# A change to a kernel

A Trainium2 kernel in raw Bass. Each change is traced through the code before it is run; then its result is given, and at the end why.

## The inputs

From the reference program:

~~~python
kernel_name = 'mk_gnn_ffn_d2_gnn_r16_ad7b88'
~~~

The reference program's inputs, by name, type and shape:

~~~text
x: float32 [6250, 256]
src: int32 [100000]
dst: int32 [100000]
edge_weight: float32 [100000]
L0_gnn_W: float32 [256, 256]
L0_gnn_bias: float32 [256]
L0_gnn_gamma: float32 [256]
L0_gnn_beta: float32 [256]
L0_ffn_attention_mask: float32 [8, 1, 1, 256]
L0_ffn_wr: float32 [256, 1]
L0_ffn_br: float32 [1]
L0_ffn_w1: float32 [256, 1024]
L0_ffn_b1: float32 [1024]
L0_ffn_w2: float32 [1024, 256]
L0_ffn_b2: float32 [256]
L1_gnn_W1: float32 [256, 256]
L1_gnn_b1: float32 [256]
L1_gnn_W2: float32 [256, 256]
L1_gnn_b2: float32 [256]
L1_gnn_eps: float32 [1]
L1_gnn_offset: float32 [256]
L1_gnn_scale: float32 [256]
L1_ffn_Wr: float32 [256, 8]
L1_ffn_br: float32 [8]
L1_ffn_ln_g: float32 [8, 256]
L1_ffn_ln_b: float32 [8, 256]
L1_ffn_W1: float32 [8, 256, 1024]
L1_ffn_b1: float32 [8, 1024]
L1_ffn_W2: float32 [8, 1024, 256]
L1_ffn_b2: float32 [8, 256]
~~~

## The kernel

This version passes the check below. Parts that the changes do not touch are left out, as marked.

~~~python
from contextlib import ExitStack, contextmanager
import concourse.bass as bass
from concourse import mybir
ALU = mybir.AluOpType
ACT = mybir.ActivationFunctionType
AX = mybir.AxisListType
F32 = mybir.dt.float32
I32 = mybir.dt.int32
U32 = mybir.dt.uint32
F32R = mybir.dt.float32r
BF16 = mybir.dt.bfloat16
P = 128
# ... lines 13 to 18 left out
EP = 125
EJ = E // EP
GC = 20
NG = EJ // GC
EG = 5
BLK = 6 * GC
NBLK = -(-EJ // BLK)
RUN = 8
TP, TB = 50, 25
RUNS_D = -(-(GC * EP + NT * (RUN - 1)) // (RUN * P))
SLOT_C = RUNS_D * RUN
BIG = 8192
CHUNKS = -(-(E + NT * (RUN - 1)) // P)
SLOTS = CHUNKS + NT - 1
TRASH = P * CHUNKS
RECORDS = TRASH + RUNS_D * P * RUN
# ... lines 35 to 43 left out
NE = 8
# ... lines 45 to 52 left out
assert EP * EJ == E and NG * GC == EJ and RUNS_D * RUN * P < BIG and CHUNKS % GSEM == 0 and SLOTS % GB == 0 and RING % GSEM == 0 and NT % GROUP == 0 and GROUPS % 2 == 1
LN_EPS = 1e-5
assert E + NT * (RUN - 1) <= NT * GB * P and CHUNKS <= NT * GB and NT - 1 < RING
assert STEPS - 1 >= NT and GB * (STEPS - 1) >= (GB + 1) * (NT - 1)
assert RUN == 8 and P == 128 and RUNS_D <= 4 and NG <= P and NG % EG == 0 and NT <= TP == 2 * TB and NBLK <= 7 and BLK <= P
# ... lines 58 to 75 left out
def build(nc, x, src, dst, edge_weight, g0_w, g0_bias, g0_gamma, g0_beta, f0_wr_in, f0_br, f0_w1, f0_b1_in, f0_w2, f0_b2_in,
          g1_w1, g1_b1, g1_w2, g1_b2, g1_eps, g1_offset, g1_scale, m_wr, m_br, m_g, m_b, m_w1, m_b1, m_w2, m_b2, out):
    dram = lambda name, shape, dt=F32: nc.dram_tensor(name, shape, dt, kind="Internal").ap()
# ... lines 79 to 89 left out
    with ctx:
        def sem(name):
            return ctx.enter_context(nc.semaphore(name))
        def sb(name, shape, dt=F32, at=None):
            return (at or ctx).enter_context(nc.sbuf_tensor(name, shape, dt))
        s = Steps(nc.vector, sem("vector_step"))
        dma_open = sem("indirect_dma_open")
        psum = ctx.enter_context(nc.psum_tensor("psum", [P, 8, BANK], F32))
        X = sb("X", [P, NT + 1, D])
        ident = sb("ident", [P, P])
        columns = sb("columns", [P, P])
        before = sb("before", [P, P])
# ... lines 102 to 146 left out
            steps(dve.tensor_tensor(spread, of[:, :, 1], of[:, :, 4], ALU.subtract))
            steps(dve.scalar_tensor_tensor(spread, spread, 0.25, spread, ALU.mult, ALU.mult))
            steps(dve.tensor_tensor(var, of[:, :, 2], of[:, :, 5], ALU.add))
            steps(dve.scalar_tensor_tensor(var, var, 1.0 / D, spread, ALU.mult, ALU.add))
        def row_moments(dve, steps):
            moments_of(dve, steps, slice(0, NT))
        var_ready, root_ready = sem("var_ready"), sem("root_ready")
        def row_rstd(dve, steps, eps, n):
            dve.tensor_scalar(rstd[:], moments[:, :, 1], eps, None, ALU.add).then_inc(var_ready, 1)
            dve.wait_ge(root_ready, n)
            steps(dve.reciprocal(rstd[:], rstd[:]))
        def row_root(act, n):
            act.wait_ge(var_ready, n)
            act.activation(rstd[:], rstd[:], ACT.Sqrt).then_inc(root_ready, 1)
        def normalise_tile(dve, to, rows, t):
            return dve.tensor_scalar(to, row(rows, t), moments[:, bass.ds(t, 1), 0], rstd[:, bass.ds(t, 1)],
                                     ALU.subtract, ALU.mult)
# ... lines 164 to 169 stand in the diff
            chunk_hot = at_early("chunk_hot", [P, 2, SLOTS], F32, 4 * SLOTS)
            rows = at_early("rows", [P, 7, 2 * P], F32, 6 * SLOTS)
            field_ints = at_early("field_ints", [P, 2, 4 * P], I32, 6 * SLOTS + 14 * P)
            src_i = here("src_i", [P, EJ], I32)
            dst_i = here("dst_i", [P, EJ], I32)
            fields = here("fields", [P, 2, EJ])
            code, w_e = fields[:, 0, :], fields[:, 1, :]
            tile_b = here("tile_b", [P, EJ], BF16)
            tile_i = code.bitcast(I32)
            hot = here("hot", [P, TP, EJ], BF16)
            in_group = here("in_group", [P, EJ])
            group_of = here("group_of", [P, NBLK, NG])
            earlier = here("earlier", [P, BLK])
            ranker, ranker_f = here("ranker", [P, P], BF16), here("ranker_f", [P, P])
            ones_b = here("ones_b", [P, 1], BF16)
            off_edges = here("off_edges", [P, 1])
            col_total = here("col_total", [P, NBLK, TP])
# ... lines 187 to 198 left out
            slot_columns = here("slot_columns", [P, 6, SLOT_COLUMNS])
            slot_rank, slot_tile_f, ring_no, slot_lo, slot_hi, slot_row = (slot_columns[:, f, :] for f in range(6))
            chunk_of_slot = here("chunk_of_slot", [P, SLOT_COLUMNS])
            slot_rows = here("slot_rows", [3 * SLOT_COLUMNS, P], I32)
            shift = here("shift", [P, NT + 1])
            edges = here("edges", [P, 2 * (NT + 1)])
            spread = here("spread", [P, EG, 2 * (NT + 1)])
            slot_no = here("slot_no", [P, SLOT_COLUMNS])
            run_no = here("run_no", [P, RUNS_D])
            over = here("over", [P, EJ])
            passed = over[:, 0:SLOT_COLUMNS * NT].rearrange("p (k t) -> p k t", t=NT)
            passed_of = over[:, SLOT_COLUMNS * NT:2 * SLOT_COLUMNS * NT].rearrange("p (k t) -> p k t", t=NT)
            ring_start = here("ring_start", [P, CHUNKS // RING])
            moved = here("moved", [P, EG, RUNS_D])
            place = here("place", [P, NG, RUNS_D], I32)
            slot_i, row_i, high_i, column_i = (here(w, [P, 2, GC], I32) for w in ("slot_i", "row_i", "high_i", "column_i"))
            to_row = here("to_row", [P, 2, GC, P])
# ... lines 216 to 222 stand in the diff
            minus_mean = here("minus_mean", [P, NT])
            small_i = value[:].rearrange("p u j f c -> p (u j f c)").bitcast(I32)[:, 0:2 * P + NBLK * NG]
            zero = to_row[:].rearrange("p u j q -> p (u j q)")
            words = 2 * RECORDS // P
            by_row = records.rearrange("(r f) -> r f", f=2)
            src_in, rest_in = sem("src_in"), sem("dst_and_weight_in")
            x_loaded = sem("x_loaded")
            pads_set = sem("pads_set")
            iota_done = sem("iota_done")
            zero_set = sem("zero_set")
            records_clear = sem("records_clear")
            consts_done, hot_done = sem("consts_done"), sem("hot_done")
            counts_made, counts_kept = sem("counts_made"), sem("counts_kept")
            COLUMN_TOTALS, SAME_GROUP, GROUP_TOTALS, SUMS_OVER_GROUPS, RANKED_TILES, FIRSTS, BASES = 1, 2, 3, 5, 7, 8, 9
            COLUMNS_KEPT, GROUPS_KEPT, RUNS_KNOWN = 1, 2, 3
            hi_kept, lo_kept, bases_moved = sem("base_hi_kept"), sem("base_lo_kept"), sem("bases_moved")
            map_ready, map_turned, map_kept = sem("map_ready"), sem("map_turned"), sem("map_kept")
            map_moved, map_in, bounds_spread = sem("map_moved"), sem("map_in"), sem("slot_bounds_spread")
            tiles_ordered = sem("tiles_ordered")
            RANKS_KNOWN, FIRSTS_KNOWN = 1, 2
            spread_ready, edges_spread, placed = sem("spread_ready"), sem("edges_spread"), sem("placed")
            ranked, slots_read = sem("ranked"), sem("slots_read")
            to_row_ready = sem("to_row_ready")
            permuted, across_kept, turned, rec_kept = (sem(w) for w in ("permuted", "across_kept", "records_turned", "rec_kept"))
# ... lines 247 to 253 stand in the diff
                return psum[0:TP, 4 + b // 4, b % 4 * BLK:b % 4 * BLK + columns_of(b)]
            def chunk_groups(k):
# ... lines 256 to 261 stand in the diff
            def tiles_in(g):
                first = max(0, g - XN_FROM) * XN_PER
                return range(first, min(NT, first + XN_PER)) if g >= XN_FROM else range(0)
            @block.sync
            def _(sp):
                sp.dma_start(src_i[0:EP, :], src.rearrange("(p j) -> p j", j=EJ)).then_inc(src_in, 16)
                sp.dma_start(dst_i[0:EP, :], dst.rearrange("(p j) -> p j", j=EJ)).then_inc(rest_in, 16)
                sp.dma_start(w_e[0:EP], edge_weight.rearrange("(p j) -> p j", j=EJ)).then_inc(rest_in, 16)
                sp.wait_ge(pads_set, 1)
                sp.dma_start(X[:, 0:NT - 1, :], by_node(x)).then_inc(x_loaded, 16)
                sp.dma_start(X[0:NLAST, NT - 1, :], x[(NT - 1) * P:N, :]).then_inc(x_loaded, 16)
                sp.wait_ge(zero_set, 1)
                sp.dma_start(records.rearrange("(q c) -> q c", q=P), zero[:, 0:words]).then_inc(records_clear, 16)
                sp.wait_ge(hi_kept, 2)
                sp.dma_start(hot[EP:EP + 1, :, :], base_hi[0:TP, :]).then_inc(bases_moved, 16)
                sp.wait_ge(lo_kept, 2)
                sp.dma_start(hot[EP + 1:EP + 2, :, :], base_lo[0:TP, :]).then_inc(bases_moved, 16)
                for t in range(NT):
                    sp.wait_ge(xn_ready, t + 1)
                    sp.dma_start(table[0][t * P:(t + 1) * P, :], xn[:, t % 4, :]).then_inc(stored[t % 4], 16)
                sp.wait_ge(map_kept, 1)
# ... lines 283 to 289 left out
                for u in range(2):
                    sp.wait_ge(scattered[u], 16 * RUNS_D * (NG // 2))
# ... lines 292 to 294 left out
            @block.gpsimd
            def _(pool):
                pool.memset(zero, 0.0).then_inc(zero_set, 1)
                pool.iota(small_i[:, 0:P], [[1, P]], base=0, channel_multiplier=0).then_inc(iota_done, 1)
                pool.iota(small_i[:, P:P + 1], [[0, 1]], base=0, channel_multiplier=1).then_inc(iota_done, 1)
                pool.iota(small_i[:, P + 8:P + 8 + SLOT_COLUMNS], [[P, SLOT_COLUMNS]], base=0, channel_multiplier=1).then_inc(iota_done, 1)
                pool.iota(small_i[:, P + 16:P + 16 + RUNS_D], [[P, RUNS_D]], base=0, channel_multiplier=1).then_inc(iota_done, 1)
                pool.iota(small_i[:, 2 * P:2 * P + NBLK * NG], [[-BLK, NBLK], [GC, NG]], base=0, channel_multiplier=-1).then_inc(iota_done, 1)
                pool.iota(tile_i, [[-1, EJ]], base=0, channel_multiplier=GC).then_inc(iota_done, 1)
                pool.wait_ge(records_clear, 16)
                def scatter(g):
                    if g % EG == 0:
                        pool.wait_ge(placed, g // EG + 1)
                    pool.wait_ge(rec_kept, g + 1)
                    if g >= 1:
                        pool.wait_ge(scattered[(g - 1) % 2], 16 * RUNS_D * ((g - 1) // 2 + 1))
                    pool.sem_inc(dma_open, 1)
# ... lines 312 to 318 stand in the diff
            def _(dve):
                dve.memset(X[:, NT - 1:NT + 1, :], 0.0).then_inc(pads_set, 1)
                dve.wait_ge(iota_done, 6)
                s(dve.tensor_copy(columns[:], small_i[:, 0:P]))
                s(dve.tensor_copy(part[:], small_i[:, P:P + 1]))
                s(dve.memset(ones_b[:], 1.0))
                s(dve.memset(hot[0:EP, NT:TP, :], 0.0))
                s(dve.tensor_copy(slot_no[:], small_i[:, P + 8:P + 8 + SLOT_COLUMNS]))
                s(dve.tensor_copy(run_no[:], small_i[:, P + 16:P + 16 + RUNS_D]))
                s(dve.tensor_scalar(ident[:], columns[:], part[:, 0:1], None, ALU.is_equal))
                s(dve.tensor_scalar(before[:], columns[:], part[:, 0:1], None, ALU.is_gt))
                s(dve.memset(ones[:], 1.0))
                s(dve.tensor_scalar(last_nodes[:], part[:], float(NLAST), None, ALU.is_lt))
                group_v = group_of[:].rearrange("p b g -> p (b g)")
                s(dve.tensor_copy(group_v, small_i[:, 2 * P:2 * P + NBLK * NG]))
                s(dve.tensor_scalar(over[:, 0:NBLK * NG], group_v, float(1 - GC), None, ALU.is_ge))
                s(dve.scalar_tensor_tensor(group_v, group_v, 0.0, over[:, 0:NBLK * NG],
                                           ALU.is_le, ALU.mult))
                s(dve.tensor_copy(in_group[0:NG, :], tile_i[0:NG, :]))
                s(dve.tensor_scalar(over[0:NG, :], in_group[0:NG, :], float(1 - GC), None, ALU.is_ge))
# ... lines 339 to 341 left out
                s(dve.scalar_tensor_tensor(ranker_f[:], ident[:], float(BIG), before[:], ALU.mult, ALU.add))
                s(dve.tensor_scalar(off_edges[:], part[:], float(EP), None, ALU.is_ge))
# ... lines 344 to 351 left out
                s(dve.tensor_scalar(tile_i[0:EP, :], src_i[0:EP, :], 7, None, ALU.logical_shift_right))
                s(dve.tensor_copy(tile_b[0:EP, :], tile_i[0:EP, :]))
                for t in range(NT):
                    dve.tensor_scalar(hot[0:EP, t, :], tile_b[0:EP, :], float(t), None, ALU.is_equal).then_inc(hot_done, 1)
# ... lines 356 to 362 left out
                s(dve.tensor_scalar(src_i[0:EP, :], src_i[0:EP, :], P - 1, None, ALU.bitwise_and))
                s(dve.scalar_tensor_tensor(code[0:EP, :], dst_i[0:EP, :], float(P), src_i[0:EP, :], ALU.mult, ALU.add))
# ... lines 365 to 373 left out
                s(dve.tensor_scalar(padded_i[0:NG, :], total[0:NG, 0:NT], float(RUN - 1), None, ALU.add))
# ... lines 375 to 378 left out
                dve.tensor_scalar(run_slot[0:NG, 0:NT], first_run[0:NG, :], float(RUN), None, ALU.mult).then_inc(counts_kept, 1)
                dve.wait_ge(counts_kept, RUNS_KNOWN)
                dve.wait_ge(counts_made, SUMS_OVER_GROUPS)
                s(dve.tensor_scalar(tile_size_wide[0:NT, :], psum[0:NT, 3, 64:64 + P], float(RUN - 1), None, ALU.add))
                s(dve.scalar_tensor_tensor(size_order[0:NT, :], psum[0:NT, 3, 0:NT], 64.0, columns[0:NT, 0:NT], ALU.mult, ALU.add))
                s(dve.scalar_tensor_tensor(own_order[0:NT, :], psum[0:NT, 3, 64:65], 64.0, part[0:NT, :], ALU.mult, ALU.add))
                s(dve.tensor_scalar(smaller[0:NT, :], size_order[0:NT, :], own_order[0:NT, 0:1], 0.0, ALU.is_lt, ALU.add,
                                    accum_out=rank[0:NT, :]))
                dve.tensor_scalar(rank_hot[0:NT, :], columns[0:NT, 0:NT], rank[0:NT, 0:1], None, ALU.is_equal).then_inc(tiles_ordered, 1)
                dve.wait_ge(tiles_ordered, RANKS_KNOWN)
                dve.wait_ge(counts_made, RANKED_TILES)
                s(dve.tensor_copy(size_of_rank[:, 0:NT], psum[:, 3, 192:192 + NT]))
                s(dve.tensor_copy(rank_tile_f[:, 0:NT], psum[:, 3, 256:256 + NT]))
                s(dve.tensor_tensor_scan(end_of_rank[:, 0:NT], ones[:, 0:NT], size_of_rank[:, 0:NT], 0.0, ALU.mult, ALU.add))
                s(dve.tensor_tensor(first_of_rank[:, 0:NT], end_of_rank[:, 0:NT], size_of_rank[:, 0:NT], ALU.subtract))
                s(dve.scalar_tensor_tensor(smaller[0:NT, :], rank_hot[0:NT, :], 1.0, first_of_rank[0:NT, 0:NT], ALU.mult, ALU.mult,
                                           accum_out=tile_first[0:NT, :]))
                dve.tensor_scalar(first_wide[0:NT, :], ident[0:NT, 0:NT], tile_first[0:NT, 0:1], None, ALU.mult).then_inc(tiles_ordered, 1)
                dve.wait_ge(hi_kept, 2)
                dve.wait_ge(counts_made, BASES)
# ... lines 399 to 404 stand in the diff
                s(dve.tensor_tensor(edges[0:NG, NT + 2:2 * NT + 2], shift[0:NG, 1:NT + 1], shift[0:NG, 0:NT], ALU.subtract))
                def spread_edges(k):
                    n = chunk_groups(k)
                    dve.tensor_tensor(spread[0:NG, 0:n, :], edges[0:NG, :].unsqueeze(1).to_broadcast([NG, n, 2 * (NT + 1)]),
                                      ident[0:NG, EG * k:EG * k + n].unsqueeze(2).to_broadcast([NG, n, 2 * (NT + 1)]),
                                      ALU.mult).then_inc(spread_ready, 1)
                def place_runs(k):
                    n = chunk_groups(k)
                    dve.wait_ge(edges_spread, k + 1)
                    of = psum[:, 7, 0:n * 2 * (NT + 1)].rearrange("p (g e) -> p g e", g=n)
                    four = [P, n, RUNS_D, NT + 1]
                    reached = over[:, 0:n * RUNS_D * (NT + 1)].rearrange("p (g d t) -> p g d t", g=n, d=RUNS_D)
                    s(dve.tensor_tensor(reached, of[:, :, 0:NT + 1].unsqueeze(2).to_broadcast(four),
                                        run_no[:].unsqueeze(1).unsqueeze(3).to_broadcast(four), ALU.is_le))
                    s(dve.tensor_tensor(reached, reached, of[:, :, NT + 1:2 * (NT + 1)].unsqueeze(2).to_broadcast(four), ALU.mult))
                    s(dve.tensor_reduce(moved[:, 0:n, :], reached, AX.X, ALU.add))
                    dve.scalar_tensor_tensor(place[:, EG * k:EG * k + n, :], run_no[:].unsqueeze(1).to_broadcast([P, n, RUNS_D]), float(RUN),
# ... lines 422 to 425 left out
                def order_slots():
                    s(dve.tensor_copy(end_i[:], end_of_rank[:, 0:NT]))
                    s(dve.tensor_scalar(end_i[:], end_i[:], 7, None, ALU.logical_shift_right))
                    s(dve.tensor_tensor(last_slot[:], end_i[:], columns[:, 0:NT], ALU.add))
# ... lines 430 to 435 left out
                    s(dve.tensor_tensor(passed, slot_no[:].unsqueeze(2).to_broadcast(wide), last_slot[:].unsqueeze(1).to_broadcast(wide), ALU.is_gt))
                    s(dve.tensor_reduce(slot_rank, passed, AX.X, ALU.add))
                    for f in range(3):
                        s(dve.tensor_tensor(passed_of, passed, rise[:, f, :].unsqueeze(1).to_broadcast(wide), ALU.mult))
# ... lines 440 to 448 left out
                    s(dve.tensor_scalar(ring_start[:], columns[:, 1:1 + rings], float(RING), None, ALU.mult))
                    s(dve.tensor_tensor(past_ring, chunk_of_slot[:].unsqueeze(2).to_broadcast([P, SLOT_COLUMNS, rings]),
                                        ring_start[:].unsqueeze(1).to_broadcast([P, SLOT_COLUMNS, rings]), ALU.is_ge))
# ... lines 452 to 454 left out
                    for h in range(2):
# ... lines 456 to 458 left out
                        s(dve.tensor_scalar(in_slot[:, of], lo, part[:, 0:1], None, ALU.is_le))
                        s(dve.scalar_tensor_tensor(in_slot[:, of], hi, part[:, 0:1], in_slot[:, of], ALU.is_gt, ALU.mult))
                        s(dve.tensor_scalar(chunk_hot[:, 0, of], first, part[:, 0:1], None, ALU.is_equal))
                        s(dve.tensor_scalar(chunk_hot[:, 1, of], first, float(P), part[:, 0:1], ALU.add, ALU.is_equal))
                def read_slots(g):
                    u = g % 2
                    dve.wait_ge(ranked, g + 1)
                    dve.tensor_reduce(slot_i[0:EP, u, :], psum[0:EP, 2 * u:2 * u + 2, 0:GC * TB].rearrange("p b (j t) -> p j b t", t=TB),
                                      AX.XY, ALU.max).then_inc(slots_read, 1)
                for g in range(NG):
                    u = g % 2
                    if u == 0:
                        read_slots(g)
                        read_slots(g + 1)
                        dve.wait_ge(slots_read, g + 2)
                        dve.tensor_scalar(row_i[0:EP], slot_i[0:EP], 3, P - 1, ALU.logical_shift_right, ALU.bitwise_and)
                        s(dve.tensor_scalar(high_i[0:EP], slot_i[0:EP], 7, 3 * RUN, ALU.logical_shift_right, ALU.bitwise_and))
# ... lines 476 to 482 stand in the diff
                                      to_column[0:EP, u, :, :].unsqueeze(1).to_broadcast([EP, 2, GC, SLOT_C]),
                                      fields[0:EP, :, g * GC:(g + 1) * GC].unsqueeze(3).to_broadcast([EP, 2, GC, SLOT_C]), ALU.mult)
                    for q in range(ROW_PIECES):
# ... lines 486 to 492 stand in the diff
                        place_runs(g // EG + 1)
                    if g == NT // STATS_PER - 1:
                        row_moments(dve, s)
                        dve.tensor_scalar(rstd[:], moments[:, :, 1], 1e-5, None, ALU.add).then_inc(var_ready, 1)
                    if g == NT // STATS_PER + 1:
                        dve.wait_ge(root_ready, 1)
                        s(dve.reciprocal(rstd[:], rstd[:]))
                        dve.scalar_tensor_tensor(minus_mean[:], moments[:, :, 0], -1.0, rstd[:], ALU.mult, ALU.mult).then_inc(scale_ready, 1)
                order_slots()
            @block.scalar
            def _(act):
                act.wait_ge(counts_made, BASES)
                act.copy(base_hi[0:TP, 0:4 * BLK], psum[0:TP, 4, 0:4 * BLK]).then_inc(hi_kept, 1)
                act.copy(base_hi[0:TP, 4 * BLK:EJ], psum[0:TP, 5, 0:EJ - 4 * BLK]).then_inc(hi_kept, 1)
                for g in range(NG):
# ... lines 508 to 517 stand in the diff
                        act.wait_ge(scale_ready, 1)
                    for t in tiles_in(g):
                        if t >= 4:
                            act.wait_ge(stored[t % 4], 16 * (t // 4))
                        act.activation(xn[:, t % 4, :], row(X, t), ACT.Identity, bias=minus_mean[:, t:t + 1],
                                       scale=rstd[:, t:t + 1]).then_inc(xn_ready, 1)
                act.wait_ge(map_turned, 1)
                act.copy(slot_rows[:], psum[0:3 * SLOT_COLUMNS, 7, 0:P]).then_inc(map_kept, 1)
            @block.tensor
            def _(pe):
                for t in range(NT):
                    pe.wait_ge(hot_done, t + 1)
                    for b in range(NBLK):
                        ins = pe.matmul(psum[0:columns_of(b), 0, b * 64 + t:b * 64 + t + 1], hot[0:EP, t, b * BLK:b * BLK + columns_of(b)],
                                        ones_b[0:EP, :], start=True, stop=True)
                ins.then_inc(counts_made, 1)
                pe.wait_ge(consts_done, 1)
                pe.matmul(psum[0:BLK, 1, 0:BLK], in_group[0:NG, 0:BLK], in_group[0:NG, 0:BLK], start=True, stop=True).then_inc(counts_made, 1)
# ... lines 536 to 551 left out
                    n = columns_of(b)
                    pe.matmul(base_bank(b), col_total[0:n, b, :], earlier[0:n, 0:n], start=True, stop=False)
                    ins = pe.matmul(base_bank(b), run_slot[0:NG, :], in_group[0:NG, b * BLK:b * BLK + n], start=False, stop=True)
                ins.then_inc(counts_made, 1)
                def edges_of(k):
                    n = chunk_groups(k)
                    pe.wait_ge(spread_ready, k + 1)
                    if k >= 1:
                        pe.wait_ge(placed, k)
                    pe.matmul(psum[:, 7, 0:n * 2 * (NT + 1)], ones[0:NG, :], spread[0:NG, 0:n, :].rearrange("p g e -> p (g e)"),
                              start=True, stop=True).then_inc(edges_spread, 1)
                def rank(g):
                    if g >= 2:
                        pe.wait_ge(slots_read, g - 1)
                    for b in range(2):
                        ins = pe.matmul(psum[:, 2 * (g % 2) + b, 0:GC * TB].rearrange("p (j t) -> p t j", t=TB), ranker[0:EP + 2, :],
                                        hot[0:EP + 2, b * TB:(b + 1) * TB, g * GC:(g + 1) * GC], start=True, stop=True)
# ... lines 569 to 577 stand in the diff
                rank(1)
                for g in range(NG):
                    u = g % 2
                    if u == 0 and g + 2 < NG:
# ... lines 582 to 588 stand in the diff
                        ins = pe.matmul(sums_of(u), value[0:EP, u, j, :, :].rearrange("p f c -> p (f c)"), to_row[0:EP, u, j, :],
                                        start=j == 0, stop=j == GC - 1)
                    ins.then_inc(permuted, 1)
                    if g % EG == 0 and g // EG + 1 < NG // EG:
                        edges_of(g // EG + 1)
                    if g >= 1:
                        turn(g - 1)
                turn(NG - 1)
                pe.wait_ge(map_ready, 1)
                pe.transpose(psum[0:3 * SLOT_COLUMNS, 7, 0:P], slot_columns[:, 0:3, :].rearrange("p f k -> p (f k)"), ident[:]).then_inc(map_turned, 1)
                for h in range(2):
                    for f in range(3):
                        to = bounds_of(f, h)
                        for k in range(4 * h, min(SLOT_COLUMNS, 4 * h + 4)):
                            n = min(P, SLOTS - k * P)
                            ins = pe.matmul(to[:, (k - 4 * h) * P:(k - 4 * h) * P + n], slot_columns[:, 3 + f, k:k + 1].to_broadcast([P, P]),
                                            ident[:, 0:n], start=True, stop=True)
                    ins.then_inc(bounds_spread, 1)
        A = sb("A", [P, 2 * UNITS, D], at=graph)
        complete = sb("complete", [1, STEPS], at=graph)
        finished = sb("finished", [1, STEPS + 1], at=graph)
        finish_tile = sb("finish_tile", [1, STEPS], I32, at=graph)
        def edge_fields(scope, name):
            return (sb(name + "source", [P, CHUNKS], I32, at=scope), sb(name + "local", [P, SLOTS], at=scope), sb(name + "weight", [P, SLOTS], at=scope))
        HB = HM // P
        norm_scope = ctx.enter_context(ExitStack())
        later_fields = -(-nc.sbuf_base // 32) * 32
        later_field = lambda name, columns, dt, before: nc.alloc_sbuf_tensor_at("e1_" + name, [P, columns], dt, offset=later_fields + 4 * before)
        later = (later_field("source", CHUNKS, I32, 0), later_field("local", SLOTS, F32, CHUNKS), later_field("weight", SLOTS, F32, CHUNKS + SLOTS))
        first_here = lambda what, shape, dt=F32: sb("f0_" + what, shape, dt, norm_scope)
        f0_first = first_here("w1", [P, KD * HB * P])
        f0_first_lo = nc.alloc_sbuf_tensor_at("f0_w1_lo", [P, KD * HB * P], F32R, offset=nc.sbuf_base - 4 * KD * HB * P)
        node_stats = sb("node_stats", [P, KD, NT + 1, 6], at=norm_scope)
# ... lines 622 to 628 left out
        class EdgeFields:
            def __init__(self, here):
                self.code_i, self.local_i = field_ints[:, 0, :], field_ints[:, 1, :]
                self.rows_in = [sem("rows_in0"), sem("rows_in1")]
                self.turned, self.slots_turned = sem("fields_turned"), sem("slots_turned")
# ... lines 634 to 649 left out
            def turn(self, pe):
                for b in range(7):
# ... lines 652 to 654 left out
                    ins = pe.transpose(psum[:, b // 4, b % 4 * P:b % 4 * P + n], rows[0:n, b, 0:2 * P:2], ident[0:n, 0:n])
                    if b in (3, 6):
                        ins.then_inc(self.turned, 1)
# ... lines 658 to 666 left out
            def make(self, dve):
                code_i, local_i = self.code_i, self.local_i
                for h, (start, end) in enumerate(self.halves(CHUNKS)):
                    dve.wait_ge(self.turned, h + 1)
# ... lines 671 to 687 left out
        class FinishedTile:
            def __init__(self, here, name):
                self.rows = here("rows", [P, D])
                self.staged, self.turned = sem(name + "staged"), sem(name + "tile_turned")
            def stage(self, act, k, t):
                wait(act, self.turned, k)
                act.copy(self.rows[:], row(A, t)).then_inc(self.staged, 1)
            def turn(self, pe, k, bank_free, times):
                wait(pe, bank_free, times)
                pe.wait_ge(self.staged, k + 1)
                for i in range(KD):
                    ins = pe.transpose(psum[:, 7, i * P:(i + 1) * P], self.rows[:, i * P:(i + 1) * P], ident[:])
                ins.then_inc(self.turned, 1)
        class NodeRows:
            def __init__(self, here):
# ... lines 703 to 706 left out
                self.xt_out, self.across, self.across_out = (sem("g0_" + w) for w in ("xt_out", "across", "across_out"))
# ... lines 708 to 712 left out
            def keep_turned(self, act, k):
                act.wait_ge(self.tile.turned, k + 1)
                act.copy(self.xt[:].rearrange("p k n -> p (k n)"), psum[:, 7, 0:D]).then_inc(self.xt_out, 1)
            def first_product(self, pe, k):
# ... lines 717 to 722 left out
                ins.then_inc(self.across, 1)
            def count(self, dve, k, t):
                dve.wait_ge(self.across, k + 1)
# ... lines 726 to 733 left out
            def keep_across(self, act, k, t):
                act.wait_ge(self.counted, k + 1)
                act.sem_inc(dma_open, 1)
                act.copy(row(A, t), psum[:, 7, D:2 * D]).then_inc(self.across_out, 1)
        class GraphTiles:
# ... lines 739 to 775 left out
            def keep_turned(self, act, k):
                act.wait_ge(self.tile.turned, k + 1)
                act.copy(self.xt[:].rearrange("p k n -> p (k n)"), psum[:, 7, 0:D]).then_inc(self.xt_out, 1)
# ... lines 779 to 854 left out
            def turn_normal(self, pe, k):
                pe.wait_ge(self.normal_ready, k + 1)
                wait(pe, self.normal_out, k)
                for i in range(KD):
                    ins = pe.transpose(psum[:, self.BANK_OF, i * P:(i + 1) * P], self.normal[:, i * P:(i + 1) * P], ident[:])
                ins.then_inc(self.normal_turned, 1)
            def keep_normal_turned(self, act, k):
                act.wait_ge(self.normal_turned, k + 1)
                wait(act, self.scored, k)
                act.copy(self.normal_t[:], psum[:, self.BANK_OF, 0:D]).then_inc(self.normal_out, 1)
# ... lines 865 to 885 left out
        def aggregate(rows, name, through_mlp, source, local, weight):
# ... lines 887 to 889 left out
            with ExitStack() as scope, nc.Block() as block:
                here = lambda what, shape, dt=F32: sb(name + what, shape, dt, scope)
# ... lines 892 to 951 left out
                def _(dve):
                    def make_routes(n, g):
                        for j in range(g * GSEM, (g + 1) * GSEM):
                            ins = dve.tensor_scalar(route[:, (n * GB + j) % (GB + GSEM), :], columns[:], local[:, n * GB + j:n * GB + j + 1],
                                                    weight[:, n * GB + j:n * GB + j + 1], ALU.is_equal, ALU.mult)
# ... lines 957 to 1012 left out
                def _(pe):
# ... lines 1014 to 1018 left out
                    for n in range(STEPS):
                        u = n % 2
                        for g in range(GROUPS_OF):
# ... lines 1022 to 1026 left out
                            _, at = nc.values_load_multi_w_load_instructions(
                                slot_ring[0:1, first:first + GSEM], engines=(mybir.EngineType.PE,), min_val=0, max_val=RING - 1,
                                skip_runtime_bounds_check_because="the ring's places are below its size")
                            for j in range(g * GSEM, (g + 1) * GSEM):
# ... lines 1031 to 1033 left out
                                ins = pe.matmul(sums_of(c), route[:, c % (GB + GSEM), :], row(got, at[j % GSEM]), start=True, stop=True)
# ... lines 1035 to 1114 left out
        assert f0_w1.shape[1] == HM
        token_scope = ctx.enter_context(ExitStack())
        with nc.Block() as block:
            here = lambda what, shape, dt=F32: sb("f0_" + what, shape, dt, token_scope)
# ... lines 1119 to 1147 left out
            normal, turned, kept = sem("ln1_normal"), sem("ln1_turned"), sem("ln1_kept")
# ... lines 1149 to 1170 left out
            class TopK:
                PRODUCTS = 12
                def __init__(self):
                    of = lambda what, shape, dt=F32: here("topk_" + what, shape, dt)
# ... lines 1175 to 1190 left out
                def search(self, dve, s):
# ... lines 1192 to 1203 left out
                    def find(keys, T, at):
                        wide = [P, DIGITS, NT]
                        for d in range(4):
                            unit = float(16 ** (3 - d))
                            s(dve.tensor_scalar(cand[:], columns[:, 1:1 + DIGITS], unit, T[:, 0:1], ALU.mult, ALU.add))
                            s(dve.tensor_tensor(self.reached[:], keys[:].unsqueeze(1).to_broadcast(wide),
                                                cand[:].unsqueeze(2).to_broadcast(wide), ALU.is_ge))
                            dve.tensor_reduce(hits[:], self.reached[:], AX.X, ALU.add).then_inc(counted, 1)
                            dve.wait_ge(counted_all, at + d + 1)
# ... lines 1213 to 1220 left out
                    s(dve.tensor_scalar(equal[:], hi[:], self.T_hi[:, 0:1], None, ALU.is_equal))
# ... lines 1222 to 1224 left out
                    s(dve.tensor_scalar(equal[:], lo[:], self.T_lo[:, 0:1], None, ALU.is_equal))
# ... lines 1226 to 1254 left out
            def _(pe):
                def turn_back(p):
                    pe.wait_ge(active, KD * (1 + -(-p // PER_STEP)))
                    wait(pe, summed, p - 1)
                    for j, t in enumerate(tiles_in(p)):
                        for k in range(KD):
                            ins = pe.transpose(psum[:, BACK[p % 2], j * D + k * P:j * D + (k + 1) * P], A[:, t, k * P:(k + 1) * P], ident[:])
                    ins.then_inc(back, 1)
                def turn(p):
                    pe.wait_ge(normal, tiles_in(p).stop)
                    wait(pe, kept, p)
                    for j in range(len(tiles_in(p))):
                        for k in range(KD):
                            ins = pe.transpose(psum[:, FORTH, j * D + k * P:j * D + (k + 1) * P], normal_of(p)[:, j, k * P:(k + 1) * P], ident[:])
                    ins.then_inc(turned, 1)
# ... lines 1270 to 1327 left out
            def _(act):
# ... lines 1329 to 1336 left out
                def keep_turned(p):
                    act.wait_ge(turned, p + 1)
                    act.copy(pair_of(A, p), psum[:, FORTH, 0:len(tiles_in(p)) * D].rearrange("p (j d) -> p j d", d=D)).then_inc(kept, 1)
                def round_x(m):
                    act.wait_ge(kept, m + 1)
                    wait(act, hid, HB * (m - 1))
                    act.copy(by_tile(xt_hi[:, m % 2, :, :]), unit_of(m)).then_inc(x_hi_ready, 1)
                def hidden(n, m):
                    wait(act, made, 2 * (m - 1))
                    for q in range(4):
# ... lines 1347 to 1354 left out
                        act.copy(ht_hi[:, m % 2, of], ht[:, of]).then_inc(h_hi, 1)
# ... lines 1356 to 1365 left out
                def keep_made(m):
                    act.wait_ge(x_ready, m + 1)
                    for j in range(2):
                        scale_rows(m, j)
                        act.wait_ge(made, 2 * m + (j + 1))
                        act.copy(A[:, 2 * m + j, :], psum[:, MADE + j, 0:D]).then_inc(made_out, 1)
                        for i in turns_behind(m, j):
                            keep_turned(i)
                act.copy(w1_hi[:], w1[:]).then_inc(high, 1)
# ... lines 1375 to 1384 left out
                act.copy(w2_hi[:], w2[:]).then_inc(high, 1)
                act.copy(b2_hi[:], b2[:]).then_inc(high, 1)
                act.copy(ones_r[:], ones[0:2, :]).then_inc(high, 1)
# ... lines 1388 to 1413 left out
            def _(dve):
# ... lines 1415 to 1456 left out
                def normalise(p):
                    wait(dve, turned, p - 1)
# ... lines 1459 to 1522 left out
        sb("later_fields", [P, -(-(later_fields - nc.sbuf_base) // 4) + CHUNKS + 2 * SLOTS], at=field_scope)
# ... lines 1524 to 1530 left out
        with ExitStack() as scope, nc.Block() as block:
            here = lambda what, shape, dt=F32: sb("e_" + what, shape, dt, scope)
            def loaded_and_low(what, shape):
                loaded = here(what, shape)
                offset = nc.sbuf_base - 4 * shape[1] * shape[2]
                return loaded, nc.alloc_sbuf_tensor_at("e_" + what + "_lo", shape, F32R, offset=offset)
# ... lines 1537 to 1551 left out
            def early(what, shape, dt=F32):
                size = 2 if dt is BF16 else 4
                for n in shape[1:]:
                    size *= n
                at, routing_at[0] = routing_at[0], routing_at[0] + (size + 31) // 32 * 32
                assert routing_at[0] <= inner_end
                return nc.alloc_sbuf_tensor_at("r_" + what, shape, dt, offset=at)
            C = 2 * NT
# ... lines 1560 to 1568 left out
            at = early("at", [P, C, NE])
# ... lines 1570 to 1588 left out
            turned, x_ready = sem("e_turned"), sem("e_x_ready")
# ... lines 1590 to 1595 left out
            def rounds(engine, start, work, loop=None):
                def at(n, u, left):
# ... lines 1598 to 1603 left out
                for n in range(start, 2):
                    work(at(n, n % 2, 4))
                with (loop or engine.Fori)(1, pairs + (PEELED - 2)) as i:
                    for u in range(2):
                        work(at(2 * i + u, u, 4))
                for r in range(4):
                    work(at(2 * pairs + (2 * PEELED - 4 + r), r % 2, 4 - r))
# ... lines 1611 to 1645 left out
            def _(pool):
# ... lines 1647 to 1671 left out
                pool.tensor_copy(columns_b[:], columns[:]).then_inc(prepared, 1)
# ... lines 1673 to 1679 left out
                wide = lambda of: of[:].unsqueeze(2).to_broadcast([P, NT, NE])
# ... lines 1681 to 1691 left out
            def _(pe):
                def work(part):
                    if part(2):
# ... lines 1695 to 1697 left out
                        for k in range(KD):
                            for j in range(2):
                                ins = pe.transpose(psum[:, 7 * u, k * MT + j * P:k * MT + (j + 1) * P],
                                                   rows[:, u, j, k * P:(k + 1) * P], ident[:])
                        ins.then_inc(turned, 1)
# ... lines 1703 to 1737 left out
                pe.matmul(psum[0:1, 7, 0:P], exp_f[:], ident[:], start=True, stop=True).then_inc(ranked, 1)
# ... lines 1739 to 1754 left out
            def _(dve):
# ... lines 1756 to 1758 left out
                def work(part):
# ... lines 1760 to 1773 left out
                    if part(2):
# ... lines 1775 to 1778 left out
                        dve.wait_ge(turned, m + 1)
                        wait(dve, hid, HB * (m - 1))
                        wait(dve, x_ready, m)
                        dve.tensor_copy(share_of[:, bass.ds(2 * m, 2)].unsqueeze(2), rows[:, u, :, D:D + NE][:, :, one])
# ... lines 1783 to 1802 left out
                numbers = columns[:, 0:NE].unsqueeze(1).to_broadcast([P, NT, NE])
                wide = lambda a: a.unsqueeze(2).to_broadcast([P, NT, NE])
                s(dve.tensor_tensor(logit[:], scores[:, 0:NT, :], router_bias[:].unsqueeze(1).to_broadcast([P, NT, NE]), ALU.add))
                def best(k, scores):
                    s(dve.tensor_reduce(top[:, :, k], scores[:], AX.X, ALU.max))
                    s(dve.tensor_tensor(picked[:], scores[:], wide(top[:, :, k]), ALU.is_equal))
                    s(dve.scalar_tensor_tensor(picked[:], picked[:], -float(NE), numbers, ALU.mult, ALU.add))
                    s(dve.tensor_reduce(pick[:], picked[:], AX.X, ALU.min))
                    s(dve.tensor_scalar(pick[:], pick[:], float(NE), None, ALU.add))
                    s(dve.tensor_tensor(hot[:, :, k, :], numbers, wide(pick[:]), ALU.is_equal))
# ... lines 1813 to 1836 left out
                for h in range(2):
                    s(dve.tensor_tensor(at[:, h * NT:(h + 1) * NT, :], psum[:, 1 + h, 0:NT * NE].rearrange("p (c e) -> p c e", e=NE),
                                        upto[:, :, h * NT:(h + 1) * NT].rearrange("p e c -> p c e"), ALU.add))
                s(dve.tensor_tensor(at[:], at[:], hot[:].rearrange("p t k e -> p (t k) e"), ALU.mult))
                s(dve.tensor_reduce(slot_f[:], at[:], AX.X, ALU.add))
# ... lines 1842 to 1844 left out
                def high_hots(g, u):
                    for c in range(2 * GROUP):
                        ins = dve.tensor_scalar(is_hi[:, u, c, :], columns_b[:, 0:SC], slot_hi[:, bass.ds(g * (2 * GROUP) + c, 1)], None, ALU.is_equal)
                    ins.then_inc(is_hi_ready, 1)
                def hots(g, u, again):
# ... lines 1850 to 1852 left out
                    for c in range(2 * GROUP):
                        ins = dve.tensor_scalar(is_lo[:, u, c, :], columns_b[:], slot_lo[:, bass.ds(g * (2 * GROUP) + c, 1)], None, ALU.is_equal)
# ... lines 1855 to 1873 left out
                for j in range(2):
                    half = lambda of: of.rearrange("p (c j) -> p c j", j=2)[:, :, j]
                    s(dve.tensor_scalar(half(pad[:]), half(psum[:, 5, 0:SC]), 0.0, past_end[:, j:j + 1], ALU.is_equal, ALU.mult))
# ... lines 1877 to 1881 left out
            def _(act):
# ... lines 1883 to 1886 left out
                def work(part):
                    if part(1):
# ... lines 1889 to 1891 left out
                        for q in range(4):
# ... lines 1893 to 1899 left out
                            act.copy(ht_hi[:, u, of], ht[:, of]).then_inc(h_hi, 1)
                    if part(2):
# ... lines 1902 to 1904 left out
                        act.copy(w1_hi[:, u, :], w1[:, u, :]).then_inc(w1_hi_ready, 1)
# ... lines 1906 to 1908 left out
                    if part(1):
# ... lines 1910 to 1912 left out
                        act.copy(w2_hi[:, u, :], w2[:, u, :]).then_inc(w2_hi_ready, 1)
# ... lines 1914 to 1930 left out
def kernel(x, src, dst, edge_weight, L0_gnn_W, L0_gnn_bias, L0_gnn_gamma, L0_gnn_beta, L0_ffn_attention_mask, L0_ffn_wr,
# ... lines 1932 to 1939 left out
    def weight_blocks(a):
        a = np.asarray(a)
        return a.reshape(NE, -1, P, a.shape[2]).transpose(0, 2, 1, 3)
# ... lines 1943 to 1954 left out
    args = {name: nc.dram_tensor("in_" + name, a.shape, mybir.dt.from_np(a.dtype), kind="ExternalInput").ap()
# ... lines 1956 to 1960 left out
~~~

## The check

Each version is built for the chip and then run in the instruction-level simulator with its race detector on. The run must end, and the outputs must be finite and agree with the reference within bounds. A version can fail by a data race, a semaphore race, a deadlock, NaN or inf, wrong values, a read of memory that it has not written, or a refusal by the build. The simulator fills memory that was never written with NaN and refuses most reads of bytes that still belong to an earlier tile.

## Change 1, to the kernel above

~~~diff
--- before.py
+++ after.py
@@ -164,6 +164,7 @@
         graph = ctx.enter_context(ExitStack())
         with ExitStack() as scope, nc.Block() as block:
             here = lambda name, shape, dt=F32: sb(name, shape, dt, scope)
+            ROW_PIECES, RECS, STATS_PER, XN_FROM, XN_PER = 4, 4, 7, 9, 2
             early = -(-(nc.sbuf_base + 18 * 4 * D) // 32) * 32
             at_early = lambda name, shape, dt, before: nc.alloc_sbuf_tensor_at(name, shape, dt, offset=early + 4 * before)
             in_slot = at_early("in_slot", [P, SLOTS], F32, 3 * SLOTS)
@@ -216,7 +217,8 @@
             to_column = here("to_column", [P, 2, GC, SLOT_C], BF16)
             value = here("value", [P, 2, GC, 2, SLOT_C])
             across = here("across", [2 * SLOT_C, 2, P])
-            rec = here("rec", [P, 2, RUNS_D, RUN, 2])
+            rec = here("rec", [P, RECS, RUNS_D, RUN, 2])
+            numbers = psum[:, 4, 0:P]
             xn = here("xn", [P, 4, D])
             tile_size_wide, tile_wide = xn[:, 0, 0:P], xn[:, 0, P:2 * P]
             size_order, rank_hot, smaller, first_wide = (xn[:, 1, 64 * i:64 * i + NT] for i in range(4))
@@ -247,7 +249,6 @@
             scattered = [sem("scattered0"), sem("scattered1")]
             scale_ready, xn_ready = sem("x_scale_ready"), sem("xn_ready")
             stored = [sem(f"xn_stored{u}") for u in range(4)]
-            ROW_PIECES, STATS_PER, XN_FROM, XN_PER = 4, 7, 9, 2
             def columns_of(b):
                 return min(BLK, EJ - b * BLK)
             def base_bank(b):
@@ -256,6 +257,8 @@
                 return min(EG, NG - EG * k)
             def sums_of(u):
                 return psum[0:2 * SLOT_C, 5 + u, 0:P]
+            def turned_of(u):
+                return psum[:, 5 + u, P:P + 2 * SLOT_C]
             def bounds_of(f, h):
                 bank, at = (((0, 0), (1, 0)), ((2, 0), (3, 0)), ((5, 0), (6, 0)))[f][h]
                 return psum[:, bank, at:at + min(BANK, SLOTS - h * BANK)]
@@ -312,7 +315,7 @@
                     for d in range(RUNS_D):
                         pool.indirect_dma_start(
                             by_row, bass.IndirectOffsetOnAxis(ap=place[:, g, d:d + 1].bitcast(U32), axis=0),
-                            rec[:, g % 2, d, :, :].rearrange("p i f -> p (i f)"), None).then_inc(scattered[g % 2], 16)
+                            rec[:, g % RECS, d, :, :].rearrange("p i f -> p (i f)"), None).then_inc(scattered[g % 2], 16)
                 for g in range(NG):
                     scatter(g)
             @block.vector
@@ -399,6 +402,7 @@
                 for bank, n in ((4, 4 * BLK), (5, EJ - 4 * BLK)):
                     at = slice((bank - 4) * 4 * BLK, (bank - 4) * 4 * BLK + n)
                     dve.tensor_tensor(base_lo[0:TP, at], psum[0:TP, bank, 0:n], base_hi[0:TP, at], ALU.subtract).then_inc(lo_kept, 1)
+                s(dve.tensor_copy(numbers, columns[:]))
                 s(dve.tensor_tensor(shift[0:NG, 0:NT], psum[0:NG, 2, 64:64 + NT], run_slot[0:NG, 0:NT], ALU.subtract))
                 s(dve.tensor_copy(edges[0:NG, 1:NT + 1], upto_run[0:NG, :]))
                 s(dve.tensor_copy(edges[0:NG, NT + 1:NT + 2], shift[0:NG, 0:1]))
@@ -476,7 +480,7 @@
                         s(dve.scalar_tensor_tensor(column_i[0:EP], slot_i[0:EP], RUN - 1, high_i[0:EP], ALU.bitwise_and, ALU.bitwise_or))
                         s(dve.tensor_tensor(to_column[0:EP].rearrange("p u j c -> p (u j) c"),
                                             column_i[0:EP].rearrange("p u j -> p (u j)").unsqueeze(2).to_broadcast([EP, 2 * GC, SLOT_C]),
-                                            columns[0:EP, 0:SLOT_C].unsqueeze(1).to_broadcast([EP, 2 * GC, SLOT_C]), ALU.is_equal))
+                                            numbers[0:EP, 0:SLOT_C].unsqueeze(1).to_broadcast([EP, 2 * GC, SLOT_C]), ALU.is_equal))
                     if g >= 2:
                         dve.wait_ge(permuted, g - 1)
                     dve.tensor_tensor(value[0:EP, u, :, :, :].rearrange("p j f c -> p f j c"),
@@ -486,7 +490,7 @@
                         of = slice(q * GC // ROW_PIECES, (q + 1) * GC // ROW_PIECES)
                         shape = [EP, GC // ROW_PIECES, P]
                         dve.tensor_tensor(to_row[0:EP, u, of, :], row_i[0:EP, u, of].unsqueeze(2).to_broadcast(shape),
-                                          columns[0:EP, :].unsqueeze(1).to_broadcast(shape), ALU.is_equal).then_inc(to_row_ready, 1)
+                                          numbers[0:EP].unsqueeze(1).to_broadcast(shape), ALU.is_equal).then_inc(to_row_ready, 1)
                     if g % EG == 0 and g // EG + 1 < NG // EG:
                         spread_edges(g // EG + 1)
                     if g % EG == 2 and g // EG + 1 < NG // EG:
@@ -508,10 +512,10 @@
                     act.wait_ge(permuted, g + 1)
                     act.copy(across[:, g % 2, :], sums_of(g % 2)).then_inc(across_kept, 1)
                     act.wait_ge(turned, g + 1)
-                    if g >= 2:
-                        act.wait_ge(scattered[g % 2], 16 * RUNS_D * (g // 2))
-                    act.copy(rec[:, g % 2, :, :, :].rearrange("p d i f -> p f (d i)"),
-                             psum[:, 4, 0:2 * SLOT_C].rearrange("p (f c) -> p f c", f=2)).then_inc(rec_kept, 1)
+                    if g >= RECS:
+                        act.wait_ge(scattered[g % 2], 16 * RUNS_D * ((g - RECS) // 2 + 1))
+                    act.copy(rec[:, g % RECS, :, :, :].rearrange("p d i f -> p f (d i)"),
+                             turned_of(g % 2).rearrange("p (f c) -> p f c", f=2)).then_inc(rec_kept, 1)
                     if g == NT // STATS_PER - 1:
                         row_root(act, 1)
                     if g == XN_FROM:
@@ -569,9 +573,7 @@
                     ins.then_inc(ranked, 1)
                 def turn(g):
                     pe.wait_ge(across_kept, g + 1)
-                    if g >= 1:
-                        pe.wait_ge(rec_kept, g)
-                    pe.transpose(psum[:, 4, 0:2 * SLOT_C], across[:, g % 2, :], ident[0:2 * SLOT_C, 0:2 * SLOT_C]).then_inc(turned, 1)
+                    pe.transpose(turned_of(g % 2), across[:, g % 2, :], ident[0:2 * SLOT_C, 0:2 * SLOT_C]).then_inc(turned, 1)
                 edges_of(0)
                 pe.wait_ge(bases_moved, 32)
                 rank(0)
@@ -582,7 +584,7 @@
                         rank(g + 2)
                         rank(g + 3)
                     if g >= 2:
-                        pe.wait_ge(across_kept, g - 1)
+                        pe.wait_ge(rec_kept, g - 1)
                     for j in range(GC):
                         if j % (GC // ROW_PIECES) == 0:
                             pe.wait_ge(to_row_ready, ROW_PIECES * g + j * ROW_PIECES // GC + 1)
~~~

### Trace

1. The hunks, in order.
 - Constants move up, and `RECS = 4` is added.
 - `rec` goes from 2 slots to `RECS` slots; `numbers = psum[:, 4, 0:P]` is new.
 - The old constant line is deleted.
 - `turned_of(u)` is new: bank 5+u, columns P to P + 2*SLOT_C.
 - The Pool scatter reads `rec[:, g % RECS]`.
 - VectorE fills `numbers` after the `base_lo` subtractions.
 - `to_column` and `to_row` compare against `numbers` instead of `columns`.
 - ScalarE's `rec` copy gets a new `scattered` wait, slot and PSUM source.
 - `turn` writes `turned_of` and loses its `rec_kept` wait.
 - PE's wait before the group's matmuls becomes `rec_kept, g - 1`.

2. Sizes. The code needs NG even (`read_slots(g + 1)`), a multiple of EG = 5, and NBLK <= 7 with BLK = 120. Bank 5 is used for bases, so EJ > 480 and NG lies between 25 and 42: 30 or 40. NG-1 is odd either way. The `xn` loop must emit all tiles from group 9 at two per group. A plausible fit is NG = 40, EJ = 800, E = 100000, NT = 49. Then RUNS_D = ceil((2500 + 343)/1024) = 3, SLOT_C = 24, 2*SLOT_C = 48, and SLOTS is about 832. The exact E is in lines left out; the parity of NG-1 does not depend on it.

3. Space and names. `rec` grows by 2*3*8*2*4 = 384 bytes per partition, which is small. `ROW_PIECES`, `RECS` and the others are set before their first use. `turned_of` ends at column 176, inside the 512-column bank. This closes.

4. `numbers`: who writes it, and is bank 4 free? VectorE has passed `dve.wait_ge(hi_kept, 2)`, so ScalarE's read of bank 4 is complete, and `counts_made, BASES` covers PE's base matmuls. The only unordered neighbour is VectorE's own `base_lo` read of bank 4, two instructions earlier, without a wait. It is a read followed by a write on one strict-FIFO queue, and the Trainium skill says the next op does not start until the pipe empties; its warning concerns a read after a write. The copy itself is wrapped in `s(...)`, as other producers whose results VectorE reads next are. Afterwards `rank` uses banks 0 to 3, sums and turns use 5 and 6, edges use 7, and `bounds_of` names 0, 1, 2, 3, 5 and 6. Nothing printed writes bank 4 again while it is read.

5. Legality of the new reads. `numbers[0:EP, 0:SLOT_C]` is fp32 in PSUM; the other input, `column_i` or `row_i`, is in SBUF. That is one PSUM tensor input per instruction on VectorE, which the skill's PSUM page allows. Values 0 to 127 are unchanged. Legal.

6. `rec` reuse. At g = 4 ScalarE waits `scattered[0]` for 16*3*(0//2 + 1) = 48, the completion of group 0, the former user of slot 0. At g = 5 it is `scattered[1]` >= 48, group 1. At g = 39 it is `scattered[1]` >= 48*(35//2 + 1) = 864, groups 1 to 35 odd. Could group 37's increments fill the count early? Pool issues `scatter(g)` only after `scattered[(g - 1) % 2]` reaches its full total for g-1, so scatters run one at a time and group 36 is issued only after 35 is complete. The wait is exact.

7. Steady state of banks 5 and 6. PE order is matmuls g, turn(g-1), matmuls g+1, turn(g). ScalarE order is the across copy of g, wait `turned` g+1, the `rec` copy of g.
 - Matmuls at g = 2 write bank 5 after `rec_kept` >= 1, so group 0's read of `turned_of(0)` is over.
 - turn(0) writes bank 5 after `across_kept` >= 1, so the across read of bank 5 is over; the group 1 matmuls went to bank 6.
 - While ScalarE reads bank 6 for across of group 1, PE may do matmuls 2 in bank 5: different banks.
 - At g = 39, matmuls in bank 6 wait `rec_kept` >= 38, covering group 37.
 The dropped `rec_kept` wait in `turn` is thus replaced, because turn(g) follows matmuls g, which waited for group g-2 in that bank. `across[:, g % 2]` is rewritten only after `permuted` g+1, issued after turn(g-2). Closed inside the loop.

8. Deadlock? Matmuls g need the `rec` copy of g-2, which needs turn(g-2), issued after matmuls g-1 and before matmuls g. The `rec` copy of g needs scatter g-4, which needs `rec_kept` g-3. No cycle.

9. Accumulation bits. turn(g-1) clears bits in bank 5+(g-1)%2, while the group left complete before it was in 5+g%2. No open accumulation group shares its bank.

10. After the loop: who uses banks 5 and 6 next? PE runs `turn(NG - 1)`, then `pe.wait_ge(map_ready, 1)`, the bank 7 transpose, and the bounds matmuls into `bounds_of(f, h)`. For f = 2 these are `(5, 0), (6, 0)`. With NG-1 odd, `turned_of(1)` is bank 6, columns 128 to 175. For h = 1 the matmuls for f = 2 write bank 6 from column 0, about 320 columns, so they cover those bytes. Does anything order ScalarE's last `rec` read before them?

11. Test of step 10. ScalarE's last read signals `rec_kept` = NG. The last PE wait on that semaphore is `pe.wait_ge(rec_kept, g - 1)` at g = NG-1, value NG-2. The last `across_kept` wait, NG, precedes the read, since the read itself waits `turned` NG. `map_ready` is a VectorE signal from `order_slots`; the printed VectorE lines of the group loop wait on `permuted` up to NG-2, `edges_spread`, `slots_read`, `ranked` and `root_ready`, none of which follows the last `rec` copy. `map_turned` and `map_kept` lead PE to ScalarE and onward, and PE does not wait on `map_kept`. Before the change this read was in bank 4, which the bounds never touch, so no wait was needed. The lines with the `map_ready` increment are left out, and nothing printed supplies an edge.

12. Bank 5: group NG-2's `rec` read precedes the across copy of NG-1 on ScalarE, and turn(NG-1) waited for `across_kept` NG. That bank closes; only bank 6 stays open.

13. Weighing. The loop, the `rec` ring and `numbers` hold up. The tail does not: ScalarE's read of bank 6 for the last group and PE's bounds matmuls into the same bank and columns have no printed ordering. In time the read probably finishes first, since `order_slots` is long, so values would likely be right; but the race detector looks for an ordering, and none is visible. The forecast is a data race in PSUM, with the unseen `order_slots` lines as the remaining doubt.

Verdict before the run: it fails with a data race (chance of passing: 23 in 100).

### Result

The version failed with a data race.

~~~text
RaceCondition: Single-core race (core 0)
WRITE(psum) without proper synchronization with prior op READ(psum) which is DVE instruction #151, but this WRITE is only synchronized with DVE instructions through #150.
Prior Instruction I-890 : DVE TensorTensor wait:S[counts_made]>=9 out=[dt.bfloat16@dst_i_set:[[1600, 50], [1, 480]]] in=[dt.float32@psum_set+2048:[[4096, 50], [1, 480]], dt.bfloat16@src_i_set:[[1600, 50], [1, 480]]] op=AluOpType.subtract  update:S[base_lo_kept]++1
Current Instruction I-892 : DVE TensorCopy out=[dt.float32@psum_set+2048:[[4096, 128], [1, 128]]] in=[dt.float32@columns_set:[[128, 128], [1, 128]]]  update:S[vector_step]++1
~~~

## Trying a fix

The prior instruction, I-890, is the `base_lo` subtraction for bank 4: it reads 480 columns of 50 partitions at element 2048, which is 4 * 512. I-892 is the added `s(dve.tensor_copy(numbers, columns[:]))`, whose 128 columns start at the same element. Between them stands only the bank 5 subtraction. VectorE never waits for DVE #151, so queue order alone separates the read from the overwrite; step 4 noticed the pair but accepted it. Each subtraction raises `lo_kept`, and a wait for 2 before the copy covers both. Placing it there leaves the subtractions unchanged. The same slip stands at the tail: step 11 found no edge from ScalarE's last `turned_of(1)` read to PE's bank 6 bounds matmuls. A wait for `rec_kept` at NG supplies it.

~~~diff
--- before.py
+++ after.py
@@ -403,4 +403,5 @@
                     at = slice((bank - 4) * 4 * BLK, (bank - 4) * 4 * BLK + n)
                     dve.tensor_tensor(base_lo[0:TP, at], psum[0:TP, bank, 0:n], base_hi[0:TP, at], ALU.subtract).then_inc(lo_kept, 1)
+                dve.wait_ge(lo_kept, 2)
                 s(dve.tensor_copy(numbers, columns[:]))
                 s(dve.tensor_tensor(shift[0:NG, 0:NT], psum[0:NG, 2, 64:64 + NT], run_slot[0:NG, 0:NT], ALU.subtract))
@@ -597,4 +598,5 @@
                         turn(g - 1)
                 turn(NG - 1)
+                pe.wait_ge(rec_kept, NG)
                 pe.wait_ge(map_ready, 1)
                 pe.transpose(psum[0:3 * SLOT_COLUMNS, 7, 0:P], slot_columns[:, 0:3, :].rearrange("p f k -> p (f k)"), ident[:]).then_inc(map_turned, 1)
~~~

The two `lo_kept` increments come before VectorE's new wait, so count 2 is reachable and orders both reads before `numbers` is filled. PE's new wait follows `turn(NG - 1)`, the last thing that ScalarE's last `rec` copy needs from PE, so it makes no cycle. No space is added. The remaining risk is another unordered access in left-out lines that touches bank 4, 5 or 6. Chance of passing: 87 in 100.

The patched version passed the check.

The pass confirms that the `lo_kept` wait cures the reported race; it was not run on a chip. "VectorE never waits" holds only up to I-892: `dve.wait_ge(ranked, g + 1)` later follows `bases_moved`. The tail is not "the same slip" but ScalarE against PE; its need rests on left-out `map_ready` lines and no run tested it alone. It also holds back the bounds matmuls outside bank 6.

## Why change 1 failed

The race detector does not take VectorE's queue order as ordering a read before a later write of the same bytes; the tool's message shows this for I-890 and I-892. Before the change `pe.wait_ge(bases_moved, 32)`, behind `sp.wait_ge(lo_kept, 2)`, protected the read from `turn`. A chip is likely unharmed: the Trainium skill's PSUM page calls VectorE's queue strict FIFO, and the same-engine hazard that its VectorE page measures is a read after a write.

The trace in hindsight. The trace forecast a data race, but by a cause that the run did not report: steps 10, 11 and 13 blamed bank 6 in the tail.

Step 4 named the true pair and let it go on "a read followed by a write on one strict-FIFO queue". Its "the next op does not start until the pipe empties" also drops that page's exception for an op that is not held.

Step 13's "`numbers` hold up" is false.

Step 2's guessed EJ = 800 fits the printed 1600 bf16 row, so NG = 40; NT = 49 stays a guess.

The bank 6 doubt rests on the left-out `map_ready` lines. The patched version adds `pe.wait_ge(rec_kept, NG)` there, so its pass does not show whether that doubt was a fault.

To carry over. When a change makes an engine overwrite PSUM bytes that the same engine has read, look for a semaphore wait that covers the read; this race detector does not take queue order as one.
